# A change to a kernel

A Trainium2 kernel in Tile for eight cores. Each change is traced through the code before it is run; then its result is given, and at the end why.

## The inputs

From the reference program:

~~~python
kernel_name = 'mk_seq_postln_d1_jaxref_r8_e239b9'
~~~

The reference program's inputs, by name, type and shape, before any split over the cores:

~~~text
L0_attn_x: bfloat16 [4, 1024, 128]
L0_attn_W_attn: bfloat16 [384, 128]
L0_attn_b_attn: bfloat16 [384]
L0_attn_W_proj: bfloat16 [128, 128]
L0_attn_b_proj: bfloat16 [128]
L0_ffn_Wr: bfloat16 [128, 8]
L0_ffn_br: bfloat16 [8]
L0_ffn_W1: bfloat16 [8, 128, 512]
L0_ffn_b1: bfloat16 [8, 512]
L0_ffn_W2: bfloat16 [8, 512, 128]
L0_ffn_b2: bfloat16 [8, 128]
~~~

## The kernel

This version passes the check below.

~~~python
import math
from contextlib import ExitStack
import ml_dtypes
import numpy as np
import concourse.bass as bass
import concourse.tile as tile
from concourse import mybir
from concourse.kernels.custom_comms.operand import get_peer_info
from concourse.libnrt import ArmIdentity
F32 = mybir.dt.float32
BF16 = mybir.dt.bfloat16
ALU = mybir.AluOpType
ACTF = mybir.ActivationFunctionType
ENG = mybir.EngineType
PSUM = bass.MemoryType.PSUM
T, C, NH, HD, E, H = 1024, 128, 16, 8, 8, 512
NM = 4
NKB = 8
def input_shard_spec():
    return {"L0_attn_x": (("core_a", "core_b"), None, None)}
def _tables():
    theta = 1.0 / 10000.0 ** (2.0 * np.arange(HD // 2, dtype=np.float32) / HD)
    seq = np.arange(1, T + 1, dtype=np.float32)
    ang = np.einsum("n,d->nd", seq, theta).astype(np.float32)
    ang = np.concatenate([ang, ang], axis=-1)
    f = (np.cos(ang) + np.sin(ang)).astype(np.float32)
    fk = np.tile(f.T, (NH, 1))
    k = np.arange(128)[:, None]
    i = np.arange(64)[None, :]
    tri = np.stack([(2 * i + j >= k) for j in range(2)]).astype(np.float32)
    rmask = np.zeros((128, 4), np.float32)
    for p in range(128):
        rmask[p, (p // HD) % 4] = 1.0
    qpos = np.stack([2 * k + j + 256 * np.arange(NM)[None, :] for j in range(2)]).astype(np.float32)
    return np.ascontiguousarray(fk), tri, rmask, np.eye(128, dtype=np.float32), qpos
def phys_of_rank(arm, r):
    base = arm.logical - arm.logical % 8
    for k in range(128):
        a = ArmIdentity(k, n=128)
        if a.logical == base + r:
            return a.pa
    raise AssertionError
ORDER = (0, 3, 2, 1)
F = ORDER[0]
REST = ((2, 2), (4, 4)) if F == 0 else ((0, 4), (4, 2))
SENDS = (ORDER[:2], ORDER[2:3], ORDER[3:])
LIMIT = 70.0 ** 2 * HD
class Task:
    def __init__(self, eng, dur, fn, deps, prio, acq, rel, ready):
        self.eng, self.dur, self.fn, self.prio, self.acq, self.rel, self.ready = eng, dur, fn, prio, acq, rel, ready
        self.deps = [d for d in deps if d is not None]
        self.start = self.end = self.tok = self.alt = None
        self.whole = self.any = False
class Sched:
    WIN = 0.12
    YS = ("y0", "y1", "y2", "y3", "y4")
    def __init__(self, tokens, free):
        self.tokens = {k: [0.0] * n for k, n in tokens.items()}
        self.free = dict(free)
        self.tasks = []
        self.last = self.gate = None
        self.now = 0.0
    def add(self, eng, dur, fn, deps=(), prio=50.0, acq=(), rel=None, ready=0.0):
        t = Task(eng, dur, fn, deps, prio, acq, rel, ready)
        self.tasks.append(t)
        return t
    def slot(self, t, at=0.0):
        c = []
        for i, k in enumerate(t.acq):
            lo = at
            if k[0] == "y":
                if self.gate.start is None:
                    continue
                lo = max(at, self.gate.end + 0.22)
            if self.tokens[k]:
                c.append((max(min(self.tokens[k]), lo), i, k))
        return min(c) if c else None
    def est(self, t):
        e = max(self.free[t.eng], t.ready)
        if t.whole and len(self.tokens["h"]) < 2:
            return None
        for d in t.deps:
            if d.start is None:
                return None
            e = max(e, d.end + (0.13 if d.eng == t.eng == "DVE" else 0.0 if d.eng == t.eng else 0.3 if d.eng == "Pool" else 0.22))
        if t.acq:
            best = self.slot(t)
            if best is None:
                return None
            e = max(e, best[0])
        return e
    def run(self):
        left = list(self.tasks)
        self.tasks = []
        while left:
            by = {}
            for t in left:
                if t.alt and (t.any or self.gate.start is not None):
                    t.eng, t.dur = min(t.alt, key=lambda a: (self.free[a[0]] if self.free[a[0]] > self.now else self.now) + a[1])
                e = self.est(t)
                if e is not None:
                    by.setdefault(t.eng, []).append((e, t))
            assert by, "no task can run"
            pick = None
            for c in by.values():
                lo = min(e for e, _ in c)
                e, t = min(((e, t) for e, t in c if e <= lo + self.WIN), key=lambda x: (x[1].prio, x[0]))
                if pick is None or e < pick[0]:
                    pick = (e, t)
            e, t = pick
            self.now = max(self.now, e)
            left.remove(t)
            t.start = e
            if t.acq:
                k = self.slot(t, e)[2]
                self.tokens[k].remove(min(self.tokens[k]))
                t.tok = k
            r = t.fn(t)
            t.end = e + (r if isinstance(r, float) else t.dur)
            self.free[t.eng] = t.end
            if t.whole:
                for k in ("PE", "ACT", "DVE", "Pool"):
                    self.free[k] = max(self.free[k], t.end)
            if t.rel is not None:
                self.tokens[t.rel.tok].append(t.end + 0.22)
def kernel(tc, ins, outs):
    nc = tc.nc
    x_in = ins["L0_attn_x"][0]
    out = outs[0]
    fk_np, tri_np, rmask_np, id_np, qpos_np = _tables()
    fk_d = nc.inline_tensor(fk_np, name="fk_tab")
    tri_d = nc.inline_tensor(tri_np.astype(ml_dtypes.bfloat16), name="tri_tab")
    rmask_d = nc.inline_tensor(rmask_np, name="rmask_tab")
    id_d = nc.inline_tensor(id_np, name="id_tab")
    qpos_d = nc.inline_tensor(qpos_np, name="qpos_tab")
    jv = nc.sync.snap(nc.sync.partition_id() & 1)
    with ExitStack() as ctx:
        P = lambda name, bufs=1, **kw: ctx.enter_context(tc.tile_pool(name=name, bufs=bufs, **kw))
        cst = P("cst")
        wk = P("wk", 8)
        pp = P("pp", 18)
        hbp = P("hbp", 4)
        sl = P("sl", 1)
        ps_a = P("ps_a", 1, space=PSUM)
        ps_h = P("ps_h", 2, space=PSUM)
        s_ctx = ctx.enter_context(ExitStack())
        ps_2 = s_ctx.enter_context(tc.tile_pool(name="ps_2", bufs=2, space=PSUM))
        ps_1 = s_ctx.enter_context(tc.tile_pool(name="ps_1", bufs=1, space=PSUM))
        C1 = lambda shape, dt, name: cst.tile(shape, dt, name=name)
        xk = C1([128, NKB, C], BF16, "xk")
        wa = C1([128, 3, C], BF16, "wa")
        xq = C1([128, NM, C], BF16, "xq")
        idf = C1([128, 128], F32, "idf")
        fk = C1([128, T], F32, "fk")
        tri = C1([128, 64], BF16, "tri")
        ba = C1([128, 3], BF16, "ba")
        rmask = C1([128, 4], F32, "rmask")
        bv = C1([128, C], BF16, "bv")
        bp = C1([128, C], BF16, "bp")
        wp = C1([128, C], BF16, "wp")
        wr = C1([128, E], BF16, "wr")
        wr0 = C1([128, E], BF16, "wr0")
        w1 = C1([128, E, H], BF16, "w1")
        w1r = C1([128, E, H], BF16, "w1r")
        w2 = C1([128, E, 4, C], BF16, "w2")
        b2p = C1([128, C], BF16, "b2p")
        xv = x_in.rearrange("(m p two) c -> two p m c", two=2, p=128)
        f0, r0, r1 = 256 * F, 128 * REST[0][0], 128 * (REST[1][0] + REST[1][1])
        nc.sync.dma_start(out=xk[:, 2 * F:2 * F + 2, :], in_=x_in[f0:f0 + 256, :].rearrange("(k p) c -> p k c", p=128))
        nc.scalar.dma_start(out=wa[:], in_=ins["L0_attn_W_attn"].rearrange("(s o) c -> o s c", s=3))
        nc.sync.dma_start(out=fk[:, f0:f0 + 256], in_=fk_d[:, f0:f0 + 256])
        nc.sync.dma_start(out=tri[:], in_=tri_d[bass.ds(jv, 1)].squeeze(0))
        nc.sync.dma_start(out=xk[:, r0 // 128:r1 // 128, :], in_=x_in[r0:r1, :].rearrange("(k p) c -> p k c", p=128))
        nc.sync.dma_start(out=fk[:, r0:r1], in_=fk_d[:, r0:r1])
        nc.sync.dma_start(out=xq[:], in_=xv[bass.ds(jv, 1)].squeeze(0))
        nc.sync.dma_start(out=wp[:], in_=ins["L0_attn_W_proj"][:, :])
        nc.sync.dma_start(out=idf[:], in_=id_d[:, :])
        nc.sync.dma_start(out=w1[0:127], in_=ins["L0_ffn_W1"][:, 0:127, :].rearrange("e d h -> d e h"))
        nc.sync.dma_start(out=w1r[:], in_=ins["L0_ffn_W1"][:, 127, :].partition_broadcast(128))
        nc.sync.dma_start(out=w1[127:128, :, :], in_=ins["L0_ffn_b1"].rearrange("e (o h) -> o e h", o=1))
        nc.sync.dma_start(out=w2[:], in_=ins["L0_ffn_W2"].rearrange("e (p c) d -> p e c d", c=4))
        qpos = C1([128, NM], F32, "qpos")
        nc.sync.dma_start(out=qpos[:], in_=qpos_d[bass.ds(jv, 1)].squeeze(0))
        idb = C1([128, 128], BF16, "idb")
        zz = C1([128, 512], BF16, "zz")
        kTg = C1([128, 4, T], BF16, "kTg")
        vx = C1([128, NKB, NH, HD + 1], BF16, "vx")
        pd = [C1([128, NH, 128], BF16, f"pd{i}") for i in range(2)]
        xTb = [C1([128, C], BF16, f"xTb{m}") for m in range(NM)]
        gT = [C1([128, 128], BF16, f"gT{m}") for m in range(NM)]
        x1T = [C1([128, C], F32, f"x1T{m}") for m in range(NM)]
        mhalf = C1([128, 1], F32, "mhalf")
        eps = C1([128, 1], F32, "eps")
        hm = C1([128, NH], BF16, "hm")
        hone = C1([NH, 1], F32, "hone")
        land = [C1([128, 8, C], BF16, f"land{m}") for m in range(NM)]
        nc.vector.memset(zz[:], 0.0)
        for g in range(4):
            nc.vector.memset(kTg[:, g, f0:f0 + 256], 0.0)
        nc.vector.memset(pd[0][:], 0.0)
        nc.vector.memset(vx[:, 2 * F:2 * F + 2], 1.0)
        nc.gpsimd.memset(idb[:], 1.0)
        nc.gpsimd.memset(hm[:], 1.0)
        nc.gpsimd.memset(hone[:], 1.0)
        nc.gpsimd.affine_select(idb[:], idb[:], [[-1, 128]], ALU.is_equal, 0.0, base=0, channel_multiplier=1)
        with nc.allow_non_contiguous_dma("small bias columns"):
            nc.gpsimd.dma_start(out=ba[:], in_=ins["L0_attn_b_attn"].rearrange("(s o) -> o s", s=3))
        nc.gpsimd.dma_start(out=rmask[:], in_=rmask_d[:, :])
        nc.gpsimd.affine_select(hm[:], hm[:], [[-HD, NH]], ALU.is_ge, 0.0, base=0, channel_multiplier=1)
        nc.gpsimd.affine_select(hm[:], hm[:], [[HD, NH]], ALU.is_ge, 0.0, base=HD - 1, channel_multiplier=-1)
        nc.gpsimd.dma_start(out=bv[:], in_=ins["L0_attn_b_attn"][256:384].partition_broadcast(128))
        nc.gpsimd.dma_start(out=bp[:], in_=ins["L0_attn_b_proj"][:].partition_broadcast(128))
        nc.gpsimd.dma_start(out=wr[0:127], in_=ins["L0_ffn_Wr"][0:127, :])
        nc.gpsimd.dma_start(out=wr0[:], in_=ins["L0_ffn_Wr"][127, :].partition_broadcast(128))
        nc.gpsimd.dma_start(out=wr[127:128], in_=ins["L0_ffn_br"][:].rearrange("(o e) -> o e", o=1))
        nc.scalar.activation(pd[1][:].rearrange("p h q -> p (h q)").rearrange("p (a b) -> p a b", b=512),
                             zz[:].unsqueeze(1).to_broadcast([128, 4, 512]), ACTF.Copy)
        for b0, bn in REST:
            for g in range(4):
                nc.gpsimd.memset(kTg[:, g, 128 * b0:128 * (b0 + bn)], 0.0)
            nc.gpsimd.memset(vx[:, b0:b0 + bn], 1.0)
        nc.gpsimd.memset(b2p[:], 0.0)
        nc.gpsimd.dma_start(out=b2p[0:8, :], in_=ins["L0_ffn_b2"][:, :])
        for t in gT:
            nc.gpsimd.memset(t[:], 0.0)
        for t in xTb + x1T:
            nc.gpsimd.memset(t[96:128], 1.0)
        nc.gpsimd.memset(mhalf[:], -0.5)
        nc.gpsimd.memset(eps[:], 1e-5)
        baf = C1([128, 3], F32, "baf")
        wrf = C1([128, E], F32, "wrf")
        wT = C1([128, 3, C], BF16, "wT")
        wpT = C1([128, C], BF16, "wpT")
        xkT = C1([128, T], BF16, "xkT")
        kT = C1([128, T], BF16, "kT")
        qT = C1([128, 512], BF16, "qT")
        qm = C1([128, NM, 4, 128], BF16, "qm")
        xr = C1([128, NM, C], F32, "xr")
        nc.gpsimd.tensor_tensor(xr[:], xq[:], bp[:].unsqueeze(1).to_broadcast([128, NM, C]), op=ALU.add)
        nc.gpsimd.tensor_copy(wrf[:], wr[:])
        nc.gpsimd.tensor_tensor(wrf[0:127], wr[0:127], wr0[0:127], op=ALU.subtract)
        for t in land:
            nc.gpsimd.memset(t[:], 0.0)
        scale = 1.0 / math.sqrt(HD)
        warm = []
        def warm_up(n, w=512):
            if not warm:
                warm.append(ps_1.tile([128, 512], F32, name="warm", tag="s"))
            for _ in range(n):
                nc.tensor.matmul(warm[0][:, 0:w], zz[:, 0:128], zz[:, 0:w], start=True, stop=True)
        sc = Sched({"h": 2, "s2": 2, "s1": 1, "acc": 1, **{k: 1 for k in Sched.YS}},
                   {"PE": 3.3, "ACT": 3.9, "DVE": 3.0, "Pool": 17.0, "none": 0.0})
        psum = {"h": ps_h, "s2": ps_2, "s1": ps_1, "acc": ps_a}
        add = sc.add
        HY = ("h",) + Sched.YS
        XA, XB = 3.3, 6.0
        def ptile(t, shape, dt, name):
            if t.tok[0] == "y":
                if not psum.get("y"):
                    s_ctx.close()
                    psum["y"] = P("ps_y", 1, space=PSUM)
                t.tile = psum["y"].tile(shape, dt, name=name, tag=t.tok)
                return t.tile
            tag = {"h": "h", "acc": "acc"}.get(t.tok, "s")
            t.tile = psum[t.tok].tile(shape, dt, name=name, tag=tag)
            return t.tile
        def wt_fn(t):
            pt = ptile(t, [128, 3, C], BF16, "pt")
            for k in range(3):
                nc.tensor.transpose(pt[:, k, :], wa[:, k, :], idb[:])
        t_baf = add("DVE", 0.1, lambda t: nc.vector.tensor_copy(baf[:], ba[:]) and None, prio=0, ready=4.0)
        t_wt = add("PE", 0.3, wt_fn, prio=0, acq=("h",), ready=3.4)
        t_w = add("ACT", 0.37, lambda t: nc.scalar.copy(wT[:], t_wt.tile[:]) and None, [t_wt], 0, rel=t_wt)
        t_x, t_k, t_g, t_v, t_q = {}, {}, {}, {}, {}
        for n, ready in ((2, 3.7), (1, 5.2), (1, 6.4)):
            add("PE", 0.33 * n, lambda t, n=n: warm_up(n, 384), [t_wt], 15, ready=ready)
        def keys_T(k0, n, ready, prio):
            def fn(t):
                px = ptile(t, [128, 512], BF16, "px")
                for q in range(n):
                    nc.tensor.transpose(px[:, q * 128:(q + 1) * 128], xk[:, k0 + q, :], idb[:])
            a = add("PE", 0.07 * n, fn, prio=prio, acq=("h",), ready=ready)
            b = add("DVE", 0.07 * n + 0.07, lambda t: nc.vector.tensor_copy(
                xkT[:, k0 * 128:(k0 + n) * 128], a.tile[:, 0:n * 128]) and None, [a], prio, rel=a)
            for q in range(n):
                t_x[k0 + q] = b
        def keys_K(k0, n, prio, ready=0.0):
            w, sl = n * 128, slice(k0 * 128, (k0 + n) * 128)
            def fn(t):
                pk = ptile(t, [128, 512], F32, "pk")
                nc.tensor.matmul(pk[:, 0:w], wT[:, 1, :], xkT[:, sl], start=True, stop=True)
            a = add("PE", 0.066 * n, fn, [t_w] + [t_x[k0 + q] for q in range(n)], prio, acq=("h",))
            b = add("DVE", 0.13 * n + 0.13, lambda t: nc.vector.scalar_tensor_tensor(
                kT[:, sl], a.tile[:, 0:w], baf[:, 1:2], fk[:, sl], op0=ALU.add, op1=ALU.mult) and None,
                [a, t_baf], prio, rel=a, ready=ready)
            def gfn(t, g0):
                for g in (g0, g0 + 1):
                    r = slice(32 * g, 32 * g + 32)
                    nc.vector.tensor_copy(kTg[r, g, sl], kT[r, sl])
            c = [add("DVE", 0.065 * n + 0.14, lambda t, g0=g0: gfn(t, g0), [b], prio + 0.1 * g0) for g0 in (0, 2)]
            for q in range(n):
                t_k[k0 + q], t_g[k0 + q] = b, c
        def keys_V(k0, n, prio):
            def fn(t):
                pv = ptile(t, [128, 4, C], F32, "pv")
                for q in range(n):
                    nc.tensor.matmul(pv[:, q, :], xkT[:, (k0 + q) * 128:(k0 + q + 1) * 128], wT[:, 2, :], start=True, stop=True)
            a = add("PE", 0.068 * n, fn, [t_w] + [t_x[k0 + q] for q in range(n)], prio, acq=("h",))
            b = add("DVE", 0.14 * n + 0.07, lambda t: nc.vector.tensor_tensor(
                vx[:, k0:k0 + n, :, 0:HD],
                a.tile[:, 0:n].rearrange("p k (h d) -> p k h d", h=NH),
                bv[:].rearrange("p (h d) -> p h d", h=NH).unsqueeze(1).to_broadcast([128, n, NH, HD]),
                op=ALU.add) and None, [a], prio, rel=a, ready=5.0)
            for q in range(n):
                t_v[k0 + q] = b
        def queries(m, prio, act=False):
            def fn(t):
                pq = ptile(t, [128, 128], F32, "pq")
                nc.tensor.matmul(pq[:], wT[:, 0, :], xkT[:, bass.ds(jpe + 256 * m, 128, 2)], start=True, stop=True)
            sl = slice(128 * m, 128 * m + 128)
            a = add("PE", 0.07, fn, [t_w, t_x[2 * m], t_x[2 * m + 1]], prio, acq=("h",))
            b = add("DVE", 0.26, lambda t: nc.vector.scalar_tensor_tensor(
                qT[:, sl], a.tile[:], baf[:, 0:1], fk[:, bass.ds(jdv + 256 * m, 128, 2)],
                op0=ALU.add, op1=ALU.mult) and None, [a, t_baf], prio, rel=a)
            def mfn(t, rs):
                for r in rs:
                    if t.eng == "ACT":
                        nc.scalar.activation(qm[:, m, r, :], qT[:, sl], ACTF.Copy, scale=rmask[:, r:r + 1])
                    else:
                        nc.vector.tensor_scalar(qm[:, m, r, :], qT[:, sl], rmask[:, r:r + 1], None, op0=ALU.mult)
            if act:
                t_q[m] = [add("ACT", 0.87, lambda t: mfn(t, (0, 1, 2)), [b], prio), add("DVE", 0.17, lambda t: mfn(t, (3,)), [b], 1.15)]
            else:
                t_q[m] = [add("DVE", 0.65, lambda t: mfn(t, range(4)), [b], prio)]
        keys_T(2 * F, 2, XA, 0)
        queries(F, 0, act=True)
        keys_K(2 * F, 2, 1)
        keys_V(2 * F, 2, 6)
        if F == 0:
            keys_T(4, 4, XB, 2)
            queries(3, 3)
            keys_T(2, 2, XB, 4)
            keys_K(2, 2, 5, ready=7.5)
            keys_V(2, 2, 6.5)
            keys_K(4, 4, 7, ready=7.5)
            keys_V(4, 4, 8)
        else:
            keys_T(0, 4, XB, 2)
            keys_K(0, 4, 3, ready=7.5)
            keys_V(0, 4, 6.5)
            keys_T(4, 2, XB, 7)
            keys_K(4, 2, 7.5)
            keys_V(4, 2, 8)
        for i, m in enumerate(ORDER[1:]):
            if m not in t_q:
                queries(m, 12 + i)
        def wp_fn(t):
            nc.tensor.transpose(ptile(t, [128, C], BF16, "ptp")[:], wp[:], idb[:])
        a = add("PE", 0.07, wp_fn, prio=9, acq=("h",), ready=9.0)
        t_wp = add("DVE", 0.13, lambda t, a=a: nc.vector.tensor_copy(wpT[:], a.tile[:]) and None, [a], 9, rel=a)
        t_w1 = [add("DVE", 0.34, lambda t, e=e: (nc.vector if t.eng == "DVE" else nc.gpsimd).tensor_tensor(
            w1[0:127, e, :], w1[0:127, e, :], w1r[0:127, e, :], op=ALU.subtract) and None, prio=34, ready=17.0)
            for e in range(E)]
        for t in t_w1:
            t.alt, t.any = (("DVE", 0.34), ("Pool", 1.15)), True
        items = []
        for n, m in enumerate(ORDER):
            kbs = [0, 1, 2, 3, 6, 7, 4, 5] if n == 1 and m == 3 else [2 * m, 2 * m + 1] + list(range(2 * m))
            for kb in kbs:
                items += [(n, m, kb, g) for g in ((0, 2) if kb == 2 * m + 1 else range(4))]
        bursts, i = [], 0
        while i < len(items):
            k = (2, 2, 1)[len(bursts) % 3]
            bursts.append(items[i:i + k])
            i += k
        is_half = lambda it: it[2] == 2 * it[1] + 1
        def runs(burst):
            r, k = [], 0
            key = lambda it: (it[0], is_half(it))
            while k < len(burst):
                l = k
                while l < len(burst) and key(burst[l]) == key(burst[k]):
                    l += 1
                r.append((k, l))
                k = l
            return r
        accs, nleft, t_av = {}, {m: 0 for m in ORDER}, {m: [] for m in ORDER}
        prev_s, prev_e, half_av = None, None, {}
        live_s, live_p, live_y = [], [], []
        for i, burst in enumerate(bursts):
            def s_fn(t, burst=burst):
                s = ptile(t, [128, 2 if t.tok == "s2" else 1, 512], F32, "s")
                live_s.append(s)
                for k, (n, m, kb, g) in enumerate(burst):
                    ks = slice(kb * 128, (kb + 1) * 128)
                    if is_half(burst[k]):
                        for gi in range(2):
                            nc.tensor.matmul(s[:, k, 256 * gi:256 * gi + 256].rearrange("p (r q) -> p r q", r=4),
                                             kTg[:, g + gi, ks], qm[:, m, :, 64:128], start=True, stop=True)
                    else:
                        nc.tensor.matmul(s[:, k, :].rearrange("p (r q) -> p r q", r=4), kTg[:, g, ks], qm[:, m, :, :],
                                         start=True, stop=True)
            deps = [prev_s] + [d for it in burst for d in t_g[it[2]][it[3] // 2:(it[3] + is_half(it)) // 2 + 1]] + [d for it in burst for d in t_q[it[1]]]
            ts = prev_s = add("PE", 0.265 * len(burst), s_fn, deps, 20 + i * 0.01, acq=("s1" if i % 3 == 2 else "s2",))
            rr = runs(burst)
            ph = {}
            for ri, (k0, k1) in enumerate(rr):
                n, m, kb, g0 = burst[k0]
                half, nk = is_half(burst[k0]), k1 - k0
                lastrun = ri == len(rr) - 1
                if half:
                    o = pd[n % 2][:, 4 * g0:4 * g0 + 8 * nk, 64:128]
                    def e_fn(t, o=o, ts=ts, k0=k0, k1=k1, lastrun=lastrun):
                        if lastrun:
                            live_s.remove(ts.tile)
                        nc.scalar.activation(o, ts.tile[:, k0:k1, :].rearrange("p k (h q) -> p (k h) q", q=64), ACTF.Exp, scale=scale)
                    te = add("ACT", 0.427 * nk + 0.05, e_fn, [ts, prev_e] + half_av.get((n - 2), []), 20 + i * 0.01, rel=ts if lastrun else None)
                    prev_e = te
                    tm = add("DVE", 0.27 * nk + 0.07, lambda t, o=o, nk=nk: (nc.vector if t.eng == "DVE" else nc.gpsimd).tensor_tensor(
                        o, o, tri[:].unsqueeze(1).to_broadcast([128, 8 * nk, 64]), op=ALU.mult) and None, [te], 4.5 if n == 0 else 18)
                    tm.alt, tm.any = (("DVE", 0.27 * nk + 0.07), ("Pool", 1.02 * nk + 0.09)), True
                    tms = [tm]
                else:
                    def e_fn(t, ts=ts, k0=k0, k1=k1, ph=ph, lastrun=lastrun):
                        if lastrun:
                            live_s.remove(ts.tile)
                        live_p.append((ph, k0, k1))
                        if "p" not in ph:
                            ph["p"] = pp.tile([128, 8, 128], BF16, name="p")
                        nc.scalar.activation(ph["p"][:, 4 * k0:4 * k1, :], ts.tile[:, k0:k1, :].rearrange("p k (r q) -> p (k r) q", r=4),
                                             ACTF.Exp, scale=scale)
                    te = add("ACT", 0.427 * nk + 0.05, e_fn, [ts, prev_e], 20 + i * 0.01, rel=ts if lastrun else None)
                    prev_e = te
                    dk = [k for k in range(k0, k1) if burst[k][2] == 2 * m]
                    tms = [te]
                    if dk:
                        def m_fn(t, ph=ph, dk=dk):
                            o = ph["p"][:, 4 * dk[0]:4 * dk[-1] + 4, 0:64]
                            (nc.vector if t.eng == "DVE" else nc.gpsimd).tensor_tensor(
                                o, o, tri[:].unsqueeze(1).to_broadcast([128, 4 * len(dk), 64]), op=ALU.mult)
                        tms = [add("DVE", 0.135 * len(dk) + 0.09, m_fn, [te], 4.5 if n == 0 else 18)]
                        tms[0].alt, tms[0].any = (("DVE", 0.135 * len(dk) + 0.09), ("Pool", 0.51 * len(dk) + 0.09)), True
                nleft[m] += 1
                def av_fn(t, burst=burst, k0=k0, k1=k1, ph=ph, n=n, m=m, half=half):
                    first = m not in accs
                    if first:
                        accs[m] = ps_a.tile([128, NH, HD + 1], F32, name="acc", tag="acc")
                    nleft[m] -= 1
                    if not half:
                        live_p.remove((ph, k0, k1))
                    for k in range(k0, k1):
                        kb, g = burst[k][2], burst[k][3]
                        for hh in range(8 if half else 4):
                            h = 4 * g + hh
                            nc.tensor.matmul(accs[m][:, h, :], pd[n % 2][:, h, :] if half else ph["p"][:, 4 * k + hh, :], vx[:, kb, h, :],
                                             start=(first and k == k0 and hh == 0), stop=nleft[m] == 0, skip_group_check=True)
                ta = add("PE", 0.025 * nk * (8 if half else 4), av_fn,
                         tms + [t_v[burst[k][2]] for k in range(k0, k1)] + t_av[m][:1], 25 + i * 0.01,
                         acq=() if t_av[m] else ("acc",))
                t_av[m].append(ta)
                if half:
                    half_av.setdefault(n, []).append(ta)
        W = lambda shape, dt, name: wk.tile(shape, dt, name=name)
        gd = {}
        def sq_task(name, src, n):
            gd[name] = C1([128, n], BF16, name)
            return add("DVE", n * 0.00055 + 0.07, lambda t: nc.vector.tensor_tensor(gd[name][:], src[:], src[:], op=ALU.mult) and None,
                       list(t_k.values()) if n == T else sum(t_q.values(), []), 2.5)
        def max_task(name, c, o, nb, dep):
            def n_fn(t):
                nc.tensor.matmul(ptile(t, [NH, 512], F32, "nr")[:], hm[:], gd[name][:, 512 * c:512 * c + 512], start=True, stop=True)
            a = add("PE", 0.3, n_fn, [dep], 2.5, acq=("h",))
            return add("DVE", 0.6, lambda t: nc.vector.tensor_reduce(
                o, a.tile[:].rearrange("p (b n) -> p b n", b=nb), mybir.AxisListType.X, ALU.max) and None, [a], 2.5, rel=a)
        kn = C1([NH, NKB], F32, "kn")
        qn = C1([NH, NKB], F32, "qn")
        gfl = C1([1, 1], F32, "gfl")
        tk, tq = sq_task("ksq", kT, T), sq_task("qsq", qT, 512)
        gm = [max_task("ksq", 0, kn[:, 0:4], 4, tk), max_task("ksq", 1, kn[:, 4:8], 4, tk), max_task("qsq", 0, qn[:], 8, tq)]
        def pr_fn(t):
            kc, pr = W([NH, NKB], F32, "kc"), W([NH, NKB], F32, "pr")
            nc.vector.tensor_tensor_scan(kc[:], kn[:], kn[:], 0.0, ALU.max, ALU.max)
            nc.vector.tensor_tensor(pr[:], kc[:], qn[:], op=ALU.mult)
            gd["f"] = W([NH, 1], F32, "gf")
            nc.vector.tensor_scalar(pr[:], pr[:], LIMIT, None, op0=ALU.is_gt, op1=ALU.add, accum_out=gd["f"][:])
        def bd_fn(t):
            nc.tensor.matmul(ptile(t, [1, 1], F32, "bd")[:], gd["f"][:], hone[:], start=True, stop=True)
        a = add("DVE", 0.4, pr_fn, gm, 2.5)
        t_bd = add("PE", 0.1, bd_fn, [a], 2.5, acq=("h",))
        t_fl = add("DVE", 0.1, lambda t: nc.vector.tensor_copy(gfl[:], t_bd.tile[:]) and None, [t_bd], 2.5, rel=t_bd)
        def slow_attention():
            S1 = lambda shape, dt, name: sl.tile(shape, dt, name=name)
            kidx = S1([128, T], F32, "kidx")
            nc.gpsimd.iota(kidx[:], [[1, T]], base=0, channel_multiplier=0, allow_small_or_imprecise_dtypes=True)
            ys = S1([128, NM, NH, HD], BF16, "ys")
            with tc.For_i(0, NH, 1) as h:
                for m in range(NM):
                    n = 2 * m + 2
                    w = n * 128
                    qh = S1([128, 128], BF16, "qh")
                    nc.vector.tensor_scalar(qh[:], qT[:, 128 * m:128 * m + 128], hm[:, bass.ds(h, 1)], None, op0=ALU.mult)
                    s = S1([128, T], F32, "ss")
                    nc.vector.tensor_scalar(s[:, 0:w], kidx[:, 0:w], qpos[:, m:m + 1], -1e38, op0=ALU.is_gt, op1=ALU.mult)
                    for c in range(0, w, 512):
                        cw = min(512, w - c)
                        sp = ps_h.tile([128, 512], F32, name="sp", tag="h")
                        nc.tensor.matmul(sp[:, 0:cw], qh[:], kT[:, c:c + cw], start=True, stop=True)
                        nc.vector.tensor_tensor(s[:, c:c + cw], s[:, c:c + cw], sp[:, 0:cw], op=ALU.add)
                    nb = S1([128, 1], F32, "nb")
                    nc.vector.tensor_reduce(nb[:], s[:, 0:w], mybir.AxisListType.X, ALU.max)
                    nc.vector.tensor_scalar(nb[:], nb[:], -scale, None, op0=ALU.mult)
                    pe = S1([128, T], BF16, "pe")
                    den = S1([128, 1], F32, "den")
                    nc.scalar.activation(pe[:, 0:w], s[:, 0:w], ACTF.Exp, bias=nb[:], scale=scale, accum_out=den[:])
                    tp = ps_h.tile([128, NKB, 128], BF16, name="tp", tag="h")
                    for k in range(n):
                        nc.tensor.transpose(tp[:, k, :], pe[:, 128 * k:128 * k + 128], idb[:])
                    pT = S1([128, NKB, 128], BF16, "pT")
                    nc.vector.tensor_copy(pT[:, 0:n], tp[:, 0:n])
                    ya = ps_h.tile([128, 1, HD], F32, name="ya", tag="h")
                    for k in range(n):
                        nc.tensor.matmul(ya[:, 0, :], pT[:, k, :], vx[:, k, bass.ds(h, 1), 0:HD].squeeze(1), start=k == 0, stop=k == n - 1)
                    nc.vector.reciprocal(den[:], den[:])
                    nc.vector.tensor_scalar(ys[:, m, bass.ds(h, 1), :], ya[:], den[:], None, op0=ALU.mult)
            for m in range(NM):
                yt = ps_h.tile([128, 128], BF16, name="yt", tag="h")
                nc.tensor.transpose(yt[:], ys[:, m].rearrange("p h d -> p (h d)"), idb[:])
                yS = S1([128, 128], BF16, "yS")
                nc.vector.tensor_copy(yS[:], yt[:])
                zs = ps_h.tile([128, C], F32, name="zs", tag="h")
                nc.tensor.matmul(zs[:], yS[:], wpT[:], start=True, stop=True)
                nc.vector.tensor_tensor(xr[:, m, :], xr[:, m, :], zs[:], op=ALU.add)
            nc.vector.memset(vx[:, :, :, 0:HD], 0.0)
            nc.vector.memset(qm[:], 0.0)
            for t in pd:
                nc.vector.memset(t[:, :, 64:128], 0.0)
            for s in live_s:
                nc.vector.memset(s[:], 0.0)
            for ph, k0, k1 in live_p:
                nc.vector.memset(ph["p"][:, 4 * k0:4 * k1, :], 0.0)
            done = [m for m, _ in live_y]
            for m, acc in accs.items():
                if m not in done:
                    nc.vector.memset(acc[:, :, 0:HD], 0.0)
                    nc.vector.memset(acc[:, :, HD:HD + 1], 1.0)
            for _, y in live_y:
                nc.vector.memset(y[:], 0.0)
        def guard_fn(t):
            flag = nc.values_load(gfl[:].bitcast(mybir.dt.int32))
            with tc.If(flag != 0, preferred_fallthrough_block=False):
                slow_attention()
        t_guard = add("PE", 0.9, guard_fn, [t_fl, t_wp] + list(t_v.values()), 2.5, ready=16.0)
        t_guard.whole = True
        s_last = prev_s
        exs = []
        t_fin = {}
        def post(n, m):
            d = {}
            cp = 10 + n * 0.1 if n < NM - 1 else 9.0
            final, late = n == NM - 1, n >= NM - 2
            def y_fn(t):
                rec = W([128, NH, 1], F32, "rec")
                nc.vector.reciprocal(rec[:], accs[m][:, :, HD:HD + 1])
                d["y"] = W([128, NH, HD], BF16, "y")
                live_y.append((m, d["y"]))
                nc.vector.tensor_tensor(d["y"][:], accs[m][:, :, 0:HD], rec[:].to_broadcast([128, NH, HD]), op=ALU.mult)
            ty = add("DVE", 0.5, y_fn, t_av[m], cp, rel=t_av[m][0])
            if not final:
                t_av[ORDER[n + 1]][0].deps.append(ty)
            def yp_fn(t):
                nc.tensor.transpose(ptile(t, [128, 128], BF16, "yp")[:], d["y"][:].rearrange("p h d -> p (h d)"), idb[:])
            a = add("PE", 0.07, yp_fn, [ty, t_guard], cp, acq=("h",))
            def yT_fn(t, a=a):
                d["yT"] = W([128, 128], BF16, "yT")
                nc.vector.tensor_copy(d["yT"][:], a.tile[:])
            b = add("DVE", 0.13, yT_fn, [a], cp, rel=a)
            def zp_fn(t):
                nc.tensor.matmul(ptile(t, [128, C], F32, "zp")[:], d["yT"][:], wpT[:], start=True, stop=True)
            a = add("PE", 0.07, zp_fn, [b, t_wp], cp, acq=HY)
            def z_fn(t, a=a):
                d["z"] = W([128, C], F32, "z")
                nc.vector.tensor_tensor(d["z"][:], a.tile[:], xr[:, m, :], op=ALU.add)
            b = add("DVE", 0.2, z_fn, [a], cp, rel=a)
            def st_fn(key, zk):
                def fn(t):
                    st = W([128, 6], F32, "st")
                    nc.vector.bn_stats(st[:], d[zk][:])
                    d["mv" + key] = W([128, 2], F32, "mv")
                    nc.vector.bn_aggr(d["mv" + key][:], st[:])
                    if key == "1" or not late:
                        d["ve"] = W([128, 1], F32, "ve")
                        nc.vector.tensor_scalar(d["ve"][:], d["mv" + key][:, 1:2], 1e-5, None, op0=ALU.add)
                return fn
            def pow_fn(t):
                d["rs"] = W([128, 1], F32, "rs")
                nc.gpsimd.tensor_tensor(d["rs"][:], d["ve"][:], mhalf[:], op=ALU.pow)
            b = add("DVE", 0.6, st_fn("1", "z"), [b], cp)
            b = add("Pool", 0.51, pow_fn, [b], cp)
            def x1_fn(t):
                d["x1"] = W([128, C], F32, "x1")
                nc.vector.tensor_scalar(d["x1"][:], d["z"][:], d["mv1"][:, 0:1], d["rs"][:], op0=ALU.subtract, op1=ALU.mult)
            tx1 = add("DVE", 0.26, x1_fn, [b], cp)
            def xp_fn(t):
                nc.tensor.transpose(ptile(t, [128, C], F32, "xp")[:], d["x1"][:], idf[:])
            a = add("PE", 0.14, xp_fn, [tx1], cp, acq=HY)
            cpy = lambda t, o, i: (nc.scalar.copy if t.eng == "ACT" else nc.vector.tensor_copy)(o, i) and None
            txT = add("DVE", 0.2, lambda t, a=a: cpy(t, xTb[m][0:127], a.tile[0:127]), [a], cp)
            b = add("DVE", 0.2, lambda t, a=a: cpy(t, x1T[m][0:127], a.tile[0:127]), [a, txT], cp + 0.02, rel=a)
            txT.alt = b.alt = (("DVE", 0.2), ("ACT", 0.19))
            def lp_fn(t):
                nc.tensor.matmul(ptile(t, [128, E], F32, "lp")[:], x1T[m][:], wrf[:], start=True, stop=True)
            a = add("PE", 0.15, lp_fn, [b], cp, acq=HY)
            def mx_fn(t, a=a):
                d["lg"] = W([128, E], F32, "lg")
                nc.vector.tensor_copy(d["lg"][:], a.tile[:])
                d["top"] = W([128, 8], F32, "top")
                nc.vector.max(d["top"][:], d["lg"][:])
                d["nm"] = W([128, 1], F32, "nm")
                nc.vector.tensor_scalar(d["nm"][:], d["top"][:, 0:1], -1.0, None, op0=ALU.mult)
            b = add("DVE", 0.48, mx_fn, [a], cp, rel=a)
            def ex_fn(t, a=a):
                d["ex"] = W([128, E], F32, "ex")
                nc.scalar.activation(d["ex"][:], d["lg"][:], ACTF.Exp, bias=d["nm"][:])
            b = add("ACT", 0.15, ex_fn, [b], cp)
            exs.append(b)
            def em_fn(t, a=a):
                em, sm = W([128, E], F32, "em"), W([128, 1], F32, "sm")
                nc.vector.scalar_tensor_tensor(em[:], d["lg"][:], d["top"][:, 1:2], d["ex"][:], op0=ALU.is_ge, op1=ALU.mult, accum_out=sm[:])
                nc.vector.reciprocal(sm[:], sm[:])
                d["g"] = W([128, E], F32, "g")
                nc.vector.tensor_scalar(d["g"][:], em[:], sm[:], None, op0=ALU.mult)
            tg = add("DVE", 0.4, em_fn, [b], cp + 0.02)
            def gt_fn(t):
                nc.tensor.transpose(ptile(t, [8, 128], F32, "gtp")[:], d["g"][:], idf[:])
            ag = add("PE", 0.14, gt_fn, [tg], 23, acq=HY)
            tgt = add("DVE", 0.2, lambda t: cpy(t, gT[m][0:8, :], ag.tile[:]), [ag], 17, rel=ag)
            tgt.alt = (("DVE", 0.2), ("ACT", 0.19))
            def b2_fn(t):
                nc.tensor.matmul(ptile(t, [128, C], F32, "b2g")[:], gT[m][:], b2p[:], start=True, stop=True)
            ab = add("PE", 0.07, b2_fn, [tgt], 23, acq=HY)
            def xb_fn(t):
                d["xb"] = W([128, C], F32, "xb")
                nc.vector.tensor_tensor(d["xb"][:], ab.tile[:], d["x1"][:], op=ALU.add)
            tg = add("DVE", 0.2, xb_fn, [ab], 16, rel=ab)
            trel = []
            for e in range(E):
                def hid_fn(t, e=e):
                    if "hbs" not in d:
                        d["hbs"] = hbp.tile([128, E, 4, 128], BF16, name="hbs")
                    hp = ptile(t, [128, 4, 128], F32, "hp")
                    for c in range(4):
                        nc.tensor.matmul(hp[:, c, :], w1[:, e, :].rearrange("p (q c) -> p c q", c=4)[:, c, :], xTb[m][:], start=True, stop=True)
                a = add("PE", 0.27, hid_fn, [txT, t_w1[e]], 40 + n, acq=HY)
                def relu_fn(t, a=a, e=e):
                    if t.eng == "ACT":
                        nc.scalar.activation(d["hbs"][:, e], a.tile[:], ACTF.Relu)
                    else:
                        nc.vector.tensor_scalar(d["hbs"][:, e], a.tile[:], 0.0, None, op0=ALU.max)
                b = add("DVE", 0.6, relu_fn, [a], 35 + n, rel=a)
                b.alt = (("DVE", 0.6), ("ACT", 0.48))
                trel.append(b)
            b = tg
            for es in ((0, 1, 2), (3, 4, 5), (6, 7)) if final else ((0, 1, 2, 3), (4, 5, 6, 7)):
                tmo = prev = None
                for e in es:
                    def out_fn(t, e=e, es=es):
                        if e == es[0]:
                            d["mo"] = {**d.get("mo", {}), es[0]: ptile(t, [128, 4, C], F32, "mo")}
                        mo = d["mo"][es[0]][:, e - es[0], :]
                        for c in range(4):
                            nc.tensor.matmul(mo, d["hbs"][:, e, c, :], w2[:, e, c, :], start=c == 0, stop=c == 3)
                    prev = add("PE", 0.27, out_fn, [trel[k] for k in es] + [prev], 24 + n * 0.1, acq=() if tmo else HY, ready=19.5)
                    tmo = tmo or prev
                for e in es:
                    def acc_fn(t, e=e, es=es):
                        if e == 0:
                            d["z2"] = W([128, C], F32, "z2")
                        nc.vector.scalar_tensor_tensor(d["z2"][:], d["mo"][es[0]][:, e - es[0], :], d["g"][:, e:e + 1],
                                                       d["z2" if e else "xb"][:], op0=ALU.mult, op1=ALU.add)
                    b = add("DVE", 0.26, acc_fn, [b, prev], 9.5 if final else 16, rel=tmo if e == es[-1] else None)
            b = add("DVE", 0.5 if late else 0.6, st_fn("2", "z2"), [b], 9)
            if not late:
                b = add("Pool", 0.51, pow_fn, [b], 9.5)
            else:
                def sd_fn(t):
                    d["sd"] = W([128, 1], F32, "sd")
                    nc.scalar.activation(d["sd"][:], d["mv2"][:, 1:2], ACTF.Sqrt, bias=eps[:])
                b = add("ACT", 0.2, sd_fn, [b, sq[0]], 9)
                def rc_fn(t):
                    d["rs"] = W([128, 1], F32, "rs")
                    nc.vector.reciprocal(d["rs"][:], d["sd"][:])
                b = add("DVE", 0.07, rc_fn, [b], 9)
            t_fin[m] = add("DVE", 0.26, lambda t: nc.vector.tensor_scalar(
                land[m][:, 0, :], d["z2"][:], d["mv2"][:, 0:1], d["rs"][:], op0=ALU.subtract, op1=ALU.mult) and None, [b], 9)
        def sq_fn(t):
            sd0 = W([128, 1], F32, "sd0")
            nc.scalar.activation(sd0[:], eps[:], ACTF.Sqrt)
        sq = [add("ACT", 1.4, sq_fn, prio=37.5)]
        for n, m in enumerate(ORDER):
            post(n, m)
        sq[0].deps = list(exs)
        sc.last, sc.gate = s_last, prev_e
        coll = tc.collective(replica_groups=[list(range(8))], shared_outs=[t[:, 1:8, :] for t in land], sems=len(SENDS))
        ov = out.rearrange("b (m p j) c -> m p b (j c)", m=NM, j=2)
        with coll as cc:
            with tc.manual_schedule(engines={ENG.PE, ENG.Activation, ENG.DVE, ENG.Pool}):
                jpe = nc.tensor.snap(nc.tensor.partition_id() & 1)
                jdv = nc.vector.snap(nc.vector.partition_id() & 1)
                warm_up(4)
                sc.run()
                print("predicted", {k: round(v + 8.6, 1) for k, v in sc.free.items()}, "last exp", prev_e.end + 8.6)
            for recv, ms in zip(cc.sems, SENDS):
                for arm in tc.SwitchCoreId([ENG.Pool], n=128):
                    r = arm.logical % 8
                    tgt = phys_of_rank(arm, 0)
                    if r:
                        info = get_peer_info(arm.pa, tgt)
                        for m in ms:
                            cc.remote_dma(land[m][:, r, :], land[m][:, 0, :], remote_sem=recv,
                                          pid=info.peer_pid, routing_id=info.peer_routing_id,
                                          dma_engine_mask=info.peer_dma_mask)
                    else:
                        if ms is SENDS[0]:
                            cc.wait_entry_barrier(synchronizes=[t[:, 1:8, :] for t in land])
                        tot = sum(bin(get_peer_info(phys_of_rank(arm, s), arm.pa).peer_dma_mask).count("1") for s in range(1, 8))
                        cc.wait_inc(recv, tot * len(ms), acquire=[land[m][:, 1:8, :] for m in ms])
                for m in ms:
                    nc.sync.dma_start(out=ov[m], in_=land[m][:].rearrange("p (b j) c -> p b (j c)", j=2))
~~~

## The check

Each version is built for the chip and then run in the instruction-level simulator with its race detector on. The run must end, and the outputs must be finite and agree with the reference within bounds. A version can fail by a data race, a semaphore race, a deadlock, NaN or inf, wrong values, a read of memory that it has not written, or a refusal by the build. The simulator fills memory that was never written with NaN and refuses most reads of bytes that still belong to an earlier tile. Tile gives a tile its slot at its first write; tiles of one tag take their slots in the order in which the code first writes them, while other ready work may be reordered; a deadlock over slots is found when the kernel is built. The race detector takes semaphore waits and drains, with what follows from them, as order. Queue order serves between TensorE's matmuls and transposes, except in the row-tile case below; on another engine it does not order a compute instruction's write after an earlier compute instruction's read, whatever the distance. It also counts as data races, when nothing orders them, two engines on one PSUM bank and 32-partition quadrant, reads included; two matmuls from different row tiles of one tiling mode into one bank and quadrant; and two Pool instructions in which different Q7 cores both read or both write the same 16 partitions, the cores being counted from each operand's start partition. A wait on an engine's compute instruction covers its earlier compute instructions. Most reads of SBUF or PSUM bytes last written under another tensor's name are refused, padding included.

## Change 1, to the kernel above

~~~diff
--- before.py
+++ after.py
@@ -45,6 +45,34 @@
 REST = ((2, 2), (4, 4)) if F == 0 else ((0, 4), (4, 2))
 SENDS = (ORDER[:2], ORDER[2:3], ORDER[3:])
 LIMIT = 70.0 ** 2 * HD
+PRIO = (
+    121, -46.5, -7.6, 203.5, -34.3, 115.3, 79, -57.1, -56.9, 65.6, 37.5, -102.8, 108.7, 45, -26.7, 2.8, 151.5, 121.7,
+    -83.3, 114.1, -53.4, -51, -141.2, -79.2, -34.8, -102.2, -9.4, -0.7, 31, -4.6, 20.2, 49.3, 118.2, -168, -17.4,
+    76.7, -35.9, 69.2, -53.3, -8, 73.8, 271.1, -86.2, -64.5, 134.5, -31.7, -57.1, 109.7, 30, 151.7, 84.7, -80.1, 17,
+    101, -58.2, -40.4, 3.8, 4.3, 89.5, 9.7, 115.3, -23.7, 71.9, -25.9, -45.6, 34.4, 116, -76.6, 78.8, -33.1, -114.6,
+    -0.3, -32, 110.2, 117.4, -12.2, 205.1, 37.7, 12.2, 44.5, -10.9, -52.2, 25.6, 181, 36.9, 34, 57.8, -191.2, 9.7,
+    -199.8, -85.6, -37.3, -63.8, -28.2, 89.3, 105.2, 50.9, 61.3, 34.8, -80.2, -60.4, 75, 44, 17.7, 96.4, -15.9,
+    -142.8, 181.7, -127.3, -49.2, 71.3, 91.7, -134.2, -152.9, 21.3, 81.1, -28.9, 85.9, -36.4, 78.3, -117.5, 83, 168.3,
+    -74.8, 114.5, -101.2, 97.7, 90.4, -132.9, -87.2, -34.8, -99.9, 76.1, -220.9, 135, -138.2, -41.9, 43.3, 121, 155.4,
+    58.6, 101.9, 14.7, 98.7, 58.3, 83.4, 3.1, -99.4, 12.9, 166.4, 58, 73.7, 226.6, -3.6, 4, -86, 55.9, -22.5, -62,
+    119.1, -64.4, -107.1, 19.6, 29.6, -27.8, 43.5, 110.5, 70.2, 80.5, -44.9, 117.3, -61, -81.4, -58.8, 19.3, -110.7,
+    -105.8, 42.1, -59.7, 31.4, -76.9, -158, -10, -37.9, 55, 153.9, 36, 84.4, 208.5, -63.3, -49.4, 133.6, 79.3, 162.2,
+    69, 110.5, -118.5, 36.8, -46.6, -162.3, 60.9, -20.5, 81, 24.7, -35.9, 90.5, 18.6, -124, 13.7, 121.7, 18.1, 52.1,
+    -28.9, 38.1, 92, -43.6, 42.7, -29.9, 103.1, -82.8, 38.9, -34.3, -82.8, -56.7, 20, -253.5, -85, 56.7, 63.1, 183.1,
+    89.1, -158.6, 185.6, -237.4, 110, 53.7, 17.7, -21.8, -83.2, -86.5, -38.4, -178.6, 94.7, -22.7, 27.5, 9.9, -24.7,
+    -107.8, 84.3, 22.5, 227.2, 33.7, 47.5, 17.8, 120.5, 17.8, -110.7, -2.4, -215.4, -29.1, -28.6, 129.2, 144.1, -5.5,
+    -188.5, -84.2, -3.9, -67.9, -94.8, 12.3, 15.3, -55.6, -45.1, 13.9, -79.1, 172.8, 31.3, -138.2, -72.2, -31, 79,
+    99.5, 54.7, -82.1, -35.9, 53.2, 92.3, -169.5, 143.7, 37, -194.5, -49.3, -28.7, -96.8, 1.8, 38.7, -22.5, 8.8,
+    -53.9, 35.6, 132.5, 40.8, 25.6, 42.6, -32.8, 45.7, -47.6, 47.1, -55.4, 47, 3.1, -26.6, -39, -64.2, -43.3, 1.7,
+    -43.8, 77.7, 91.4, -11.4, -35.4, 5, 6.4, 104, -115.1, -146.9, 79.1, -80.2, 195.2, 40.2, -20.8, -6.6, 114.9, -28.8,
+    -40.3, 18.5, -44.9, 3.6, -40.5, 82.4, -52.9, -109.5, 5.1, -20.7, 149.3, -74.9, -6.1, -57.6, 112.5, 57.5, -29.2,
+    47.8, -21.5, -9.1, 16.4, 52.2, 50.3, 76.9, -13.3, 72, 64.4, 7.7, 21.4, -48, 36.7, 70.6, -59.4, 25.9, -51.6,
+    -109.3, -25.6, -36.4, -124.1, 37, -97.1, -2.9, 28.9, -0.3, -100.1, 66.1, -33.8, -14.8, 96, 165.5, 9.9, 17.7,
+    -50.1, -125.6, 17.2, 75.3, 8.3, 55.3, 137.8, -74, 125.6, -102.7, 6.3, -50.4, 115.3, -41.6, 83.8, 115.6, -23.8,
+    84.2, -16, -159.9, 114.4, 9.9, 91.6, -24.4, 115.9, -75, 35.2, -48.9, 77, 198.5, 129.3, 55.5, 126.6, -67.7, -18.2,
+    60.4, 17, 7.1, -91.9, 65.2, -49.3, -10.1, -116.9, -43.3, 45.3, -152.5, -60.3, -44.1, 109.4, 50.5, -14.1, -154.3,
+    -50.6, 57.2,
+)
 class Task:
     def __init__(self, eng, dur, fn, deps, prio, acq, rel, ready):
         self.eng, self.dur, self.fn, self.prio, self.acq, self.rel, self.ready = eng, dur, fn, prio, acq, rel, ready
@@ -90,6 +118,8 @@
             e = max(e, best[0])
         return e
     def run(self):
+        for t, p in zip(self.tasks, PRIO, strict=True):
+            t.prio = p
         left = list(self.tasks)
         self.tasks = []
         while left:
@@ -272,8 +302,9 @@
         t_wt = add("PE", 0.3, wt_fn, prio=0, acq=("h",), ready=3.4)
         t_w = add("ACT", 0.37, lambda t: nc.scalar.copy(wT[:], t_wt.tile[:]) and None, [t_wt], 0, rel=t_wt)
         t_x, t_k, t_g, t_v, t_q = {}, {}, {}, {}, {}
+        t_warm = []
         for n, ready in ((2, 3.7), (1, 5.2), (1, 6.4)):
-            add("PE", 0.33 * n, lambda t, n=n: warm_up(n, 384), [t_wt], 15, ready=ready)
+            t_warm.append(add("PE", 0.33 * n, lambda t, n=n: warm_up(n, 384), [t_wt], 22, ready=ready))
         def keys_T(k0, n, ready, prio):
             def fn(t):
                 px = ptile(t, [128, 512], BF16, "px")
@@ -400,7 +431,7 @@
                     else:
                         nc.tensor.matmul(s[:, k, :].rearrange("p (r q) -> p r q", r=4), kTg[:, g, ks], qm[:, m, :, :],
                                          start=True, stop=True)
-            deps = [prev_s] + [d for it in burst for d in t_g[it[2]][it[3] // 2:(it[3] + is_half(it)) // 2 + 1]] + [d for it in burst for d in t_q[it[1]]]
+            deps = t_warm * (i == 2) + [prev_s] + [d for it in burst for d in t_g[it[2]][it[3] // 2:(it[3] + is_half(it)) // 2 + 1]] + [d for it in burst for d in t_q[it[1]]]
             ts = prev_s = add("PE", 0.265 * len(burst), s_fn, deps, 20 + i * 0.01, acq=("s1" if i % 3 == 2 else "s2",))
             rr = runs(burst)
             ph = {}
~~~

### Trace

1. Hunks, in order.
 - `PRIO = (...)`: a module tuple of numbers. No buffer is touched.
 - `for t, p in zip(self.tasks, PRIO, strict=True): t.prio = p`: replaces every task's priority. It can alter the emission order of PE, ACT, DVE and Pool work, hence the order of claims on tags `h`, `hbs`, `y0..y4` and several wk tags.
 - `t_warm` collects the three warm-up tasks (PSUM tile `warm`, tag `s` of `ps_1`).
 - `deps = t_warm * (i == 2) + ...`: burst 2 now depends on those three.

2. Does `strict=True` raise? Tasks in creation order: `t_baf`, `t_wt`, `t_w` and three warm-ups are 6. `F` is 0, so the first block (T 2, queries with `act` 4, K 4, V 2) gives 12. The branch gives 2+3+2+4+2+4+2 = 19, and queries for m=2 and m=1 give 6. That is 43; `wp` adds 2 and `t_w1` 8, giving 53.
 Items are 6+30+22+14 = 72, so bursts of 2,2,1 number 43. Bursts (5,6), (25,26), (27,28), (35,36) and (57,58) split into two runs, giving 48 runs. Masks: 6 half runs and 11 diagonal runs. So 43+96+17 = 156, reaching 209. The norm check adds 2+6+3 = 11, the guard 1, `sq` 1: 222. `post` makes 54 tasks for n=0,1 and 55 for n=2,3: 218. The total is 440.
 The tuple's rows, counted cumulatively, reach 18, 35, 53, 71, 89, 106, 123, 140, 159, 176, 194, 212, 230, 247, 264, 281, 298, 316, 334, 351, 369, 386, 403, 421, 438, and the last row's two make 440. The zip closes exactly.

3. Can `warm` be written after its slot has gone to a score tile? `ps_1` has one buffer with tag `s`; the first `s1` user is burst 2, since `i % 3 == 2`. Before, priority 15 against 20 kept the warm-ups earlier. Now the dependency forces all three to be emitted before burst 2, and they need only `t_wt`, so no cycle forms. Closed by `t_warm * (i == 2)`.

4. Does any consumer rely on priority for following its producer? `est` returns None while a dependency has `start is None`, so every listed edge is also an emission edge, and Tile adds the semaphores. Places with Python state:
 - `accs[m]`: all later av tasks carry `t_av[m][:1]`, so the first created is the first emitted and alone has `start` true. `nleft[m]` is decremented at emission, so `stop` falls on whichever is last.
 - The next acc waits through `t_av[ORDER[n + 1]][0].deps.append(ty)`, and `ty` depends on every av of its m.
 - `pd[n % 2]`: a half exp for n depends on all of `half_av.get(n - 2)`, complete when created. The mask precedes the av through `tms`.
 - `d["rs"]` and, for n=0 and n=1, `d["ve"]` are rebound in the second norm, which follows z2, xb and x1; x1 is the last user of the first `d["rs"]`.
 - `d["mo"]`: within a group, outs are chained through `prev`, and the accs wait on the last one.
 - `hbs`: outs wait on `trel[k] for k in es`.
 - Both `xp` copies: the second depends on `txT` and is the one releasing the tile.

5. Can the guard move to a bad place? It now has priority 38.9. Its deps cover `t_fl`, `t_wp` and all `t_v`. `t_fl` covers all kT through `list(t_k.values())` and all qm through `sum(t_q.values(), [])`. Some kTg copies may follow it, but they read kT, which the slow path leaves alone, while qm is zeroed there. `whole` demands two free `h` tokens, each token returning only when its releasing task is emitted. Every post chain waits on the guard at `yp`, so no later `h` user can starve it. `live_s`, `live_p`, `live_y` and `accs` are read at emission, so the resets cover what is live at the position taken.

6. Can `s_ctx.close()` come while score tiles remain in use? A `y` token needs `self.gate.start`, and the gate is the last exp of the `prev_e` chain. All score matmuls and exps are emitted by then, and burst 2 has forced the warm-ups. Closed.

7. Can `h` or `y` tokens run out for good? A `mo` tile holds its token until its accs, which need `xb`, hence tokens for `gt` and `b2`. Two early `mo` tiles could hold both `h` tokens before the gate. The exp chain needs no `h`, so the gate opens and five `y` tokens arrive, which `gt` and `b2` may take.
 In the numbers, m=0 has `gt` -21.8 and `b2` -86.5 while several of its hid tasks sit at 9.9 to 33.7, so `gt` wins before all eight relus end. `gt` has -49.3, -74.9 and -41.6 for the others. `b2` of the last m is 115.6, but seven held `mo` tiles out of nine would be needed to block it, with the earlier blocks already draining. No stall is seen.

8. Does the `p` tag overflow? `pp` has 18 buffers and the scheduler has no token for them. If 18 tiles await their av, the next exp would wait on an av that may lie behind a blocked score matmul on PE: a cycle. A full burst of two costs ACT about 0.9 and PE 0.53 for scores plus 0.2 for av. PE therefore has slack before the gate, and `run` takes the earliest start, using priority only within 0.12. An av with a bad number still runs when scores wait for a slot.
 The long wait is for `acc`. For m=0 the masks have -40.4, 9.7, -25.9 and -76.6, and `ty` -82.8, so they are not left behind in the preparation. Even a delay to about 18 would put roughly ten n=1 tiles in flight. At later switches `ty` is 31.3 and -20.8; DVE's competing relus are limited by two `h` tokens, so a wait of some microseconds adds few tiles. An exact count was not formed; 18 looks out of reach.

9. Do the wk tags exceed 8 buffers? `st`, `mv` and `rs` are written at most twice per m, eight in all; others fewer. `hbp` has 4 for four `hbs`. No reuse is needed, whatever the order.

10. Do new orders create bank or engine races? Different tiles live at the same time have different banks, and same-bank pairs on two engines are tile accesses that receive semaphores. Matmul groups in one bank (`mo`, `hp`, `pv`) run within a task or a chained group. The Trainium skill's PSUM page says a `first_mm` clears bits of the whole bank; in `mo` each column group ends before the next begins, and in `acc` only the very first matmul starts. Closed.

11. Weighing: the tuple length matches, the order of `warm`, which no edge held, has gained one, and the orders listed in step 4 are held by deps. The riskiest new access is the warm matmul into the `ps_1` slot, closed by `t_warm * (i == 2)`. The residual risk is a slot deadlock over `p`. The forecast is a pass.

Verdict before the run: it passes the check (chance of passing: 85 in 100).

### Result

The version passed the check.

## Why change 1 passed

A near version deadlocked:

~~~text
concourse.bass_interp.DeadlockException: Deadlock detected!
Tile s_315 (needed by I-316, InstMatmult from kernel.py::428) is waiting for a slot of tag 's' (without tag= or offset=, a tile's tag is its name) of pool 'ps_1' (bufs=1); all of that tag's slots are held by warm_258.
If the tiles on a line above must be live at the same time, raise bufs= for their tag or give some of them another tag.
Core 0, ins I-317, InstMatmult from kernel.py::428 deadlocked waiting for instruction I-316, InstMatmult from kernel.py::428 to start in instruction I-317
[cut]
~~~

From that version to this one:

~~~diff
--- before.py
+++ after.py
@@ -303,6 +303,7 @@
         t_w = add("ACT", 0.37, lambda t: nc.scalar.copy(wT[:], t_wt.tile[:]) and None, [t_wt], 0, rel=t_wt)
         t_x, t_k, t_g, t_v, t_q = {}, {}, {}, {}, {}
+        t_warm = []
         for n, ready in ((2, 3.7), (1, 5.2), (1, 6.4)):
-            add("PE", 0.33 * n, lambda t, n=n: warm_up(n, 384), [t_wt], 22, ready=ready)
+            t_warm.append(add("PE", 0.33 * n, lambda t, n=n: warm_up(n, 384), [t_wt], 22, ready=ready))
         def keys_T(k0, n, ready, prio):
             def fn(t):
@@ -431,5 +432,5 @@
                         nc.tensor.matmul(s[:, k, :].rearrange("p (r q) -> p r q", r=4), kTg[:, g, ks], qm[:, m, :, :],
                                          start=True, stop=True)
-            deps = [prev_s] + [d for it in burst for d in t_g[it[2]][it[3] // 2:(it[3] + is_half(it)) // 2 + 1]] + [d for it in burst for d in t_q[it[1]]]
+            deps = t_warm * (i == 2) + [prev_s] + [d for it in burst for d in t_g[it[2]][it[3] // 2:(it[3] + is_half(it)) // 2 + 1]] + [d for it in burst for d in t_q[it[1]]]
             ts = prev_s = add("PE", 0.265 * len(burst), s_fn, deps, 20 + i * 0.01, acq=("s1" if i % 3 == 2 else "s2",))
             rr = runs(burst)
~~~

The version passes because the ordering of the warm-ups before burst 2, which no dependency had enforced, is now a dependency. `warm_up` writes one PSUM tile, `warm`, with `tag="s"` in `ps_1`, opened with `bufs=1`. It takes no scheduler token, so `acq=("s1",)` does not know that the slot is in use. The first task to take `s1` is burst 2, through `"s1" if i % 3 == 2`.

The rule, which the message states for slots, is that a tile waits while all slots of its tag are held. If a warm-up is emitted after burst 2's matmuls, `warm_258` keeps the slot for a matmul that stands behind `s_315` on TensorE, and neither can proceed.

In the near version the warm-ups depended only on `[t_wt]`, and `PRIO` overwrites their 22 with arbitrary numbers (203.5, -34.3, 115.3), so one could fall behind burst 2. Its message names exactly this pair: `s_315` waiting for tag `s` of `ps_1`, held by `warm_258`. Here `t_warm * (i == 2)` puts all three into burst 2's deps; `est` returns None until each has a `start`, so the last use of `warm` is emitted first. In the kernel before the change, priority 15 against 20 and upward, with ready times of at most 6.4, kept the order.

On a chip. No chip run of this version is shown, and a pass in the simulator leaves that open.

The trace in hindsight. The forecast was right, and step 3 decided it: it names the slot, the first `s1` user and the edge. The recount of 440 tasks in step 2 holds. The edges of step 4 and the count of eight in step 9 stand. Step 7 is false in its numbers for the last m, which it reads one place too early in `PRIO`: its `gt` has 83.8 and its `b2` -23.8, not -41.6 and 115.6. Steps 7 and 8 rested on estimates ("looks out of reach"); the pass settles that neither the `h`/`y` tokens nor the 18 `p` buffers deadlock with this tuple.

To carry over. When task priorities of a list scheduler are replaced, look for tiles allocated outside its token accounting, such as a one-buffer tag shared with scores, and check that an explicit dependency orders their last use before the next tile of that tag.
